# A change to a kernel

A Trainium2 kernel in Tile for eight cores. Each change is traced through the code before it is run; then its result is given, and at the end why.

## The inputs

From the reference program:

~~~python
kernel_name = 'mk_adj_preln_d2_adj_512_ff51d0'
_drawn_inputs = setup_float32
def setup_float32(seed: int = 0):
    np.random.seed(seed)
    _w = jnp.asarray
    def _rec_inputs():
        import jax
        import jax.numpy as jnp
        _gk = jax.random.key(0)
        x = -0.000125 + 0.9999 * jax.random.normal(jax.random.fold_in(_gk, 1), (16, 1024, 512), jnp.float32)
        _a = jax.random.bernoulli(jax.random.fold_in(_gk, 2), 0.03125, (1024, 1024))
        _af = _a.astype(jnp.float32)
        adj = _af
        return x, adj
    x, adj = _rec_inputs()
    def _L0_gnn_setup():
        import jax, jax.numpy as jnp
        import numpy as np
        ALPHA = 0.2
        key = jax.random.key(0)
        k0, k1, k2, k3 = jax.random.split(key, 4)
        B, N, C, F = (64, 1024, 512, 512)
        x = jax.random.normal(k0, (B, N, C), dtype=jnp.float32)
        W = jax.random.normal(k1, (C, F), dtype=jnp.float32) * (1.414 / np.sqrt(C + F))
        a = jax.random.normal(k2, (2 * F, 1), dtype=jnp.float32) * (1.414 / np.sqrt(2 * F + 1))
        beta = jnp.ones((1,), dtype=jnp.float32)
        mask = (jax.random.uniform(k3, (N, N)) < 0.3).astype(jnp.float32)
        return {'x': x, 'W': W, 'a': a, 'beta': beta, 'mask': mask}
    _L0_gnn_all = _L0_gnn_setup()
    _L0_gnn_in = {k: v for k, v in _L0_gnn_all.items() if k in ('W', 'a', 'beta', )}
    del _L0_gnn_all
    def _L1_gnn_setup():
        import jax, jax.numpy as jnp
        import numpy as np
        B, N, D, O = (8, 4096, 512, 512)
        key = jax.random.key(0)
        k1, k2, k3, k4 = jax.random.split(key, 4)
        x = jax.random.normal(k1, (B, N, D), dtype=jnp.float32)
        adj = jax.random.uniform(k2, (N, N), dtype=jnp.float32)
        weight = jax.random.normal(k3, (D, O), dtype=jnp.float32) * 0.02
        bias = jax.random.normal(k4, (O,), dtype=jnp.float32) * 0.02
        return {'x': x, 'adj': adj, 'weight': weight, 'bias': bias}
    _L1_gnn_all = _L1_gnn_setup()
    _L1_gnn_in = {k: v for k, v in _L1_gnn_all.items() if k in ('weight', 'bias', )}
    del _L1_gnn_all
    return {
        "x": x,
        "adj": adj,
        "L0_gnn_W": _L0_gnn_in["W"],
        "L0_gnn_a": _L0_gnn_in["a"],
        "L0_gnn_beta": _L0_gnn_in["beta"],
        "L1_gnn_weight": _L1_gnn_in["weight"],
        "L1_gnn_bias": _L1_gnn_in["bias"],
    }
def setup_float32(seed=0):
    import zlib
    import numpy as np
    out = dict(_drawn_inputs(seed))
    spreads = {}
    factors = {'L0_gnn_a': 8.0, 'L1_gnn_bias': 8.0}
    for name, (base, spread) in spreads.items():
        noise = np.random.default_rng([zlib.crc32(name.encode()), seed]).standard_normal(out[name].shape)
        drawn = base * np.exp(spread * noise) if base else spread * noise
        out[name] = jnp.asarray(drawn.astype(out[name].dtype))
    for name, factor in factors.items():
        out[name] = (out[name] * factor).astype(out[name].dtype)
    return out
def setup_inputs():
    return {k: jnp.asarray(v).astype(jnp.bfloat16) for k, v in setup_float32(0).items()}
~~~

## The kernel

This version passes the check below.

~~~python
import concourse.bass as bass
import concourse.tile as tile
from concourse import mybir
from concourse.libnrt import (
    PhysicalAddress,
    get_dma_mask_from_physical,
    logical_to_physical_core_id,
)
from concourse.masks import make_identity
ACT = mybir.ActivationFunctionType
ALU = mybir.AluOpType
F32 = mybir.dt.float32
BF16 = mybir.dt.bfloat16
ENG = mybir.EngineType
P = 128
NT = 8
C = 512
KC = 4
EPS = 1e-5
SLOPE = 0.2
PR = {
    "ap": ["DVE", "DVE", "DVE", "POOL", "DVE", "POOL", "DVE", "POOL"],
    "va": ([0, 1] * 4, [0, 1] * 4),
    "prep": -209,
    "tail": 196,
    "xb": (517, 501),
    "ln": -432,
    "lnd": 157,
    "s1": 211,
    "h1": 374,
    "h1d": 178,
    "adj": -1301,
    "sm1": -1045,
    "sm1d": -122,
    "att1": -420,
    "l1": (0, -106, 312, 401),
    "ev": ["DVE", "ACT", "ACT", "DVE", "DVE", "DVE", "DVE", "DVE"],
    "h0": -343,
    "lm": ([0, 1, 0, 0, 0, 0, 0, 1], [0, 1, 0, 0, 1, 1, 1, 1]),
    "ue": ([1, 0, 0, 0, 0, 0, 0, 0], [0, 0, 0, 1, 0, 0, 0, 0]),
    "he": (["ACT", "DVE", "DVE", "ACT", "ACT", "DVE", "ACT", "DVE"], ["DVE", "DVE", "ACT", "ACT", "ACT", "DVE", "ACT", "ACT"]),
}
class Token:
    def __init__(self, res):
        self.res, self.left = res, 0
class Op:
    def __init__(self, eng, dur, prio, fn, deps, acq, use, lag=0.0):
        self.lag = lag
        self.eng, self.dur, self.prio, self.fn = eng, dur, prio, fn
        self.deps = [d for d in deps if d is not None]
        self.acq, self.use = acq, use
        self.end = None
class Plan:
    LAT = 0.13
    def __init__(self, slots):
        self.free = dict(slots)
        self.ops = []
    def token(self, res):
        return Token(res)
    def add(self, eng, dur, prio, fn, deps=(), acq=(), use=(), lag=0.0):
        op = Op(eng, dur, prio, fn, deps, list(acq), list(use), lag)
        for tk in op.use:
            tk.left += 1
        self.ops.append(op)
        return op
    def order(self):
        import heapq
        users = {}
        missing = {}
        for op in self.ops:
            missing[op] = len(op.deps)
            for d in op.deps:
                users.setdefault(d, []).append(op)
        ready_at = {op: 0.0 for op in self.ops}
        engines = {op.eng: 0.0 for op in self.ops}
        waiting = {e: [] for e in engines}
        for op in self.ops:
            if missing[op] == 0:
                waiting[op.eng].append(op)
        now, events, out, seq = 0.0, [], [], 0
        pending = []
        while len(out) < len(self.ops):
            for ev in [p for p in pending if p[0] <= now + 1e-9]:
                pending.remove(ev)
                self.free[ev[1]] += 1
            for e in engines:
                if engines[e] > now + 1e-9:
                    continue
                best = None
                for op in waiting[e]:
                    if ready_at[op] > now + 1e-9 or any(self.free[t.res] <= 0 for t in op.acq):
                        continue
                    if best is None or op.prio < best.prio:
                        best = op
                if best is None:
                    continue
                waiting[e].remove(best)
                for t in best.acq:
                    self.free[t.res] -= 1
                best.start, best.end = now, now + best.dur
                engines[e] = best.end
                heapq.heappush(events, best.end)
                out.append(best)
                for t in best.use:
                    t.left -= 1
                    t.last = max(getattr(t, "last", 0.0), best.end + best.lag)
                    if t.left == 0:
                        pending.append((t.last + self.LAT, t.res))
                        heapq.heappush(events, t.last + self.LAT)
                for u in users.get(best, ()):
                    missing[u] -= 1
                    lat = best.lag + (0.07 if u.eng == e else self.LAT)
                    ready_at[u] = max(ready_at[u], best.end + lat)
                    heapq.heappush(events, best.end + lat)
                    if missing[u] == 0:
                        waiting[u.eng].append(u)
            if len(out) == len(self.ops):
                break
            nxt = None
            while events:
                t = heapq.heappop(events)
                if t > now + 1e-9:
                    nxt = t
                    break
            assert nxt is not None, "no group can start"
            now = nxt
        self.span = max(op.end for op in self.ops)
        return out
def input_shard_spec():
    return {"x": (("core_a", "core_b", "hbm"), None, None)}
def kernel(tc: tile.TileContext, ins: dict, outs: list) -> None:
    nc = tc.nc
    x, adj, w0 = ins["x"], ins["adj"], ins["L0_gnn_W"]
    avec, beta = ins["L0_gnn_a"], ins["L0_gnn_beta"]
    w1, bias = ins["L1_gnn_weight"], ins["L1_gnn_bias"]
    out = outs[0]
    groups = [list(range(8))]
    from contextlib import ExitStack
    with ExitStack() as es:
        pool = lambda name, bufs=1, **kw: es.enter_context(tc.sbuf_pool(name=name, bufs=bufs, **kw))
        const = pool("const")
        persist = pool("persist")
        arena = pool("arena")
        arena2 = pool("arena2")
        small = pool("small", 6)
        dram = es.enter_context(tc.tile_pool(name="dram", bufs=1, space=bass.MemoryType.DRAM))
        s2d = dram.tile([2 * NT, P], F32, name="s2d")
        work = pool("work", 2)
        ps = es.enter_context(tc.psum_pool(name="ps", bufs=7))
        ps_s = es.enter_context(tc.psum_pool(name="ps_s", bufs=1))
        xg = [[persist.tile([P, 2, C], BF16, name=f"x{b}_{g}") for g in range(4)] for b in range(2)]
        xt = [[xg[b][t // 2][:, t % 2, :] for t in range(NT)] for b in range(2)]
        a_sb = const.tile([P, 2, 4], BF16, name="a_sb")
        beta_b = const.tile([P, 1], BF16, name="beta_b")
        w1s = const.tile([P, KC, C], BF16, name="w1s")
        bias_b = arena.tile([P, C], BF16, name="bias_b", offset=43008)
        biasm1 = const.tile([P, C], F32, name="biasm1")
        adjT = persist.tile([P, NT, 1024], BF16, name="adjT")
        hn2 = [[persist.tile([P, C], BF16, name=f"hn2{b}_{t}") for t in range(NT)] for b in range(2)]
        hnT = [[arena.tile([P, KC, 512], BF16, name=f"hnT{b}_{g}", offset=(2 * b + g) * 4096) for g in range(2)] for b in range(2)]
        wT = arena.tile([P, KC, 4, P], BF16, name="wT", offset=16384)
        w0s = arena.tile([P, KC, C], BF16, name="w0s", offset=36864)
        adjg = [arena2.tile([P, 2, 1024], BF16, name=f"adj{g}", offset=4096 * g) for g in range(4)]
        adjs = [adjg[t // 2][:, t % 2, :] for t in range(NT)]
        h = [
            [arena.tile([P, C], BF16, name=f"h0_{t}", offset=20480 + 1024 * t) for t in range(NT)],
            [arena2.tile([P, C], BF16, name=f"h1_{t}", offset=16384 + 1024 * t) for t in range(NT)],
        ]
        s28 = [arena.tile([P, 1024], F32, name="s28_0", offset=28672), arena2.tile([P, 1024], F32, name="s28_1", offset=24576)]
        s22 = [arena.tile([P, 1024], F32, name="s22_0", offset=32768), arena2.tile([P, 1024], F32, name="s22_1", offset=28672)]
        s1 = [const.tile([P, 2, NT], F32, name=f"s1_{b}") for b in range(2)]
        ident = const.tile([P, P], BF16, name="ident")
        mv1 = [const.tile([P, NT, 2], F32, name=f"mv1_{b}") for b in range(2)]
        identb = const.tile([P, P], BF16, name="identb")
        identf = arena.tile([P, P], F32, name="identf", offset=40960)
        mhalf = const.tile([P, 8], F32, name="mhalf")
        beta_f = const.tile([P, 1], F32, name="beta_f")
        v_sb = const.tile([P, KC, 2], BF16, name="v_sb")
        v2b = arena.tile([P, KC, P], BF16, name="v2b", offset=44032)
        N_L, N_P, N_PT = 3, 3, 4
        ring = {"L": (32768, 4096, N_L), "Pm": (32768 + 4096 * N_L, 2048, N_P), "PT": (32768 + 4096 * N_L + 2048 * N_P, 2048, N_PT)}
        turns = {k: 0 for k in ring}
        def rotating(kind, shape, dt):
            base, size, n = ring[kind]
            k = turns[kind]
            turns[kind] += 1
            return arena2.tile(shape, dt, name=f"{kind}{k}", offset=base + size * (k % n))
        pl = Plan({"bk": 7, "sps": 1, "hn": 3, "L": N_L, "Pm": N_P, "PT": N_PT, "t": 2, "r": 2, "u": 2, "x1p": 5, "yT": 2, "ost": 3})
        add, token = pl.add, pl.token
        def load(at, dst, srcap, prio):
            return add("IN%d" % prio, at, 0, lambda: nc.sync.dma_start(out=dst, in_=srcap))
        loads = []
        clock = [2.0]
        def queue(dst, srcap, us):
            clock[0] += us
            loads.append((dst, srcap))
            return add("IN%d" % len(loads), clock[0], 0, None)
        ld_x = [[None] * NT, [None] * NT]
        def load_x(b, g, n):
            for k in range(n):
                srcap = x[b, (2 * g + k * 2 // n) * P : (2 * g + (k + 1) * 2 // n) * P, :].rearrange("(t p) c -> p t c", p=P)
                o = queue(xg[b][g][:, k * 2 // n : (k + 1) * 2 // n, :], srcap, 0.78 / n)
                for t in range(k * 2 // n, (k + 1) * 2 // n):
                    ld_x[b][2 * g + t] = o
        load_x(0, 0, 2)
        load_x(0, 1, 1)
        ld_w0 = queue(w0s[:], w0[:, :].rearrange("(k p) f -> p k f", p=P), 1.5)
        ld_a = queue(a_sb[:], avec[:, :].rearrange("(s p k) o -> p s (k o)", s=2, k=4), 0.05)
        load_x(0, 2, 1)
        load_x(0, 3, 1)
        ld_beta = queue(beta_b[:], beta[:].partition_broadcast(P), 0.05)
        ld_adj = []
        for g in range(4):
            o = queue(adjg[g][:], adj[2 * g * P : (2 * g + 2) * P, :].rearrange("(t p) m -> p t m", p=P), 1.55)
            ld_adj += [o, o]
        for g in range(4):
            load_x(1, g, 1)
        ld_bias = queue(bias_b[:], bias[:].partition_broadcast(P), 0.4)
        ld_w1 = queue(w1s[:], w1[:, :].rearrange("(k p) f -> p k f", p=P), 1.5)
        add("SP", clock[0] - 4.0, -2000, None)
        V = {}
        def mk_const():
            make_identity(nc, ident[:])
            nc.gpsimd.tensor_copy(identf[:], ident[:])
            nc.gpsimd.memset(mhalf[:], -0.5)
        o_const = add("POOL", 1.0, -1000, mk_const)
        o_beta = add("POOL", 0.2, -900, lambda: nc.gpsimd.tensor_copy(beta_f[:], beta_b[:]), [ld_beta])
        o_beta = add("POOL", 0.35, -900, lambda: nc.gpsimd.tensor_scalar(identb[:], ident[:], beta_f[:], 0.0, op0=ALU.mult, op1=ALU.add), [o_beta, o_const])
        o_bias = add("POOL", 1.45, 60, lambda: nc.gpsimd.tensor_scalar(biasm1[:], bias_b[:], -1.0, None, op0=ALU.add), [ld_bias])
        def prep_v():
            w0k = w0s.rearrange("p c (q k) -> p c k q", k=4)
            evs = []
            for ct in range(KC):
                tk = token("bk")
                def tr(ct=ct):
                    V["wtp", ct] = ps.tile([P, NT, P], BF16, tag="bank", name="bank")
                    for k in range(4):
                        nc.tensor.transpose(V["wtp", ct][:, k, :], w0k[:, ct, k, :], ident[:])
                o = add("PE", 0.4, -480 + ct, tr, [ld_w0, o_const], [tk], [tk])
                evs.append(add("ACT", 0.5, -480 + ct, lambda ct=ct: nc.scalar.copy(wT[:, ct], V["wtp", ct][:, 0:4, :]), [o], [], [tk]))
            tk = token("sps")
            def mmv():
                V["vps"] = ps_s.tile([P, KC, 2], F32, name="sps")
                for ct in range(KC):
                    for k in range(4):
                        nc.tensor.matmul(V["vps"][:, ct, :], lhsT=wT[:, ct, k, :], rhs=a_sb[:, :, k], start=(k == 0), stop=(k == 3))
            o = add("PE", 1.0, -470, mmv, evs + [ld_a], [tk], [tk])
            o1 = add("DVE", 0.1, -470, lambda: nc.vector.tensor_copy(v_sb[:], V["vps"][:]), [o], [], [tk])
            o2 = add("DVE", 0.4, -469, lambda: nc.vector.tensor_copy(v2b[:], v_sb[:, :, 1:2].to_broadcast([P, KC, P])), [o1])
            return o1, o2
        def stats(keys, srcs, prio, depss):
            n, key0, os_ = len(keys), keys[0], []
            for q, key in enumerate(keys):
                def f(q=q, key=key):
                    if q == 0:
                        if key0[0] == "ln1":
                            V[key0, "mvs"] = mv1[key0[1]][:, key0[2] : key0[2] + n, :]
                        else:
                            V[key0, "mvs"] = small.tile([P, n, 2], F32, name="mvs")
                    V[key, "mv"] = V[key0, "mvs"][:, q, :]
                    st = V[key, "st"] = small.tile([P, 6], F32, name="st")
                    nc.vector.bn_stats(st[:], srcs[q]())
                o = add("DVE", 0.61, prio, f, list(depss[q]) + os_[:1])
                def f2(key=key):
                    nc.vector.bn_aggr(V[key, "mv"], V[key, "st"][:])
                os_.append(add("DVE", 0.09, prio, f2, [o]))
            def f3():
                ve = V[key0, "ve"] = small.tile([P, n], F32, name="ve")
                nc.vector.tensor_scalar(ve[:], V[key0, "mvs"][:, :, 1], EPS, None, op0=ALU.add)
            o = add("DVE", 0.07, prio, f3, os_)
            def f4():
                rs = V[key0, "rss"] = small.tile([P, n], F32, name="rss")
                nc.gpsimd.tensor_tensor(rs[:], V[key0, "ve"][:], mhalf[:, 0:n], op=ALU.pow)
            o = add("POOL", 0.51, prio, f4, [o, o_const])
            def f5():
                nm = V[key0, "nms"] = small.tile([P, n], F32, name="nms")
                nc.vector.scalar_tensor_tensor(nm[:], V[key0, "mvs"][:, :, 0], -1.0, V[key0, "rss"][:], op0=ALU.mult, op1=ALU.mult)
                for q, key in enumerate(keys):
                    V[key, "rs"], V[key, "nmr"] = V[key0, "rss"][:, q : q + 1], nm[:, q : q + 1]
            return add("DVE", 0.07, prio, f5, [o])
        o_hnT = [[None] * NT, [None] * NT]
        def lh(b, t, k):
            return hnT[b][t // 4][:, k, (t % 4) * P : (t % 4 + 1) * P]
        def ln1(b, ts, prio, engs):
            keys = [("ln1", b, t) for t in ts]
            o = stats(keys, [lambda t=t: xt[b][t] for t in ts], prio, [[ld_x[b][t]] for t in ts])
            for k, t in enumerate(ts):
                ln1_tile(b, t, prio + k, engs[k], keys[k], o)
        def ln1_tile(b, t, prio, apply_eng, key, o):
            tkh = token("hn")
            def ap():
                hn = V[key, "hn"] = work.tile([P, C], BF16, name="hn", bufs=3)
                mv, rs, nm = V[key, "mv"], V[key, "rs"], V[key, "nmr"]
                if apply_eng == "ACT":
                    nc.scalar.activation(hn[:], xt[b][t], ACT.Identity, bias=nm, scale=rs)
                elif apply_eng == "POOL":
                    nc.gpsimd.tensor_scalar(hn[:], xt[b][t], rs, nm, op0=ALU.mult, op1=ALU.add)
                else:
                    nc.vector.tensor_scalar(hn[:], xt[b][t], rs, nm, op0=ALU.mult, op1=ALU.add)
            if b == 1:
                def ap():
                    hn = V[key, "hn"] = work.tile([P, C], BF16, name="hn", bufs=3)
                    nc.scalar.activation(hn[:], xt[b][t], ACT.Relu, bias=V[key, "nmr"], scale=V[key, "rs"])
                o = add("ACT", 0.72, prio, ap, [o], [tkh], [tkh])
                dst = hnT[b][t // 4][:, :, (t % 4) * P : (t % 4 + 1) * P]
                o_hnT[b][t] = add("SP", 1.16, prio, lambda: nc.sync.dma_start_transpose(out=dst, in_=V[key, "hn"][:]), [o], [], [tkh], lag=2.0)
                return
            o = add(apply_eng, {"ACT": 0.72, "POOL": 0.65, "DVE": 0.33}[apply_eng], prio, ap, [o], [tkh], [tkh])
            tk = token("bk")
            def tr():
                tp = V[key, "tp"] = ps.tile([P, NT, P], BF16, tag="bank", name="bank")
                for k in range(KC):
                    nc.tensor.transpose(tp[:, k, :], V[key, "hn"][:, k * P : (k + 1) * P], ident[:])
            o = add("PE", 0.3, prio, tr, [o, o_const], [tk], [tk, tkh])
            dst = hnT[b][t // 4][:, :, (t % 4) * P : (t % 4 + 1) * P]
            o_hnT[b][t] = add("ACT", 0.49, prio, lambda: nc.scalar.activation(dst, V[key, "tp"][:, 0:4, :], ACT.Relu), [o], [], [tk])
        def smm(b, prio, ov1, ov2):
            oo = []
            for g in range(2):
                tk = token("bk")
                def f(g=g):
                    sp = V["s2", b, g] = ps.tile([P, 512], F32, tag="bank", name="bank")
                    for k in range(KC):
                        nc.tensor.matmul(sp[:], lhsT=v2b[:, k, :], rhs=hnT[b][g][:, k, :], start=(k == 0), stop=(k == KC - 1))
                o = add("PE", 1.06, prio + g, f, o_hnT[b][4 * g : 4 * g + 4] + [ov2], [tk], [tk])
                oo.append(add("ACT", 0.5, prio + g, lambda g=g: nc.scalar.mul(s22[b][:, g * 512 : (g + 1) * 512], V["s2", b, g][:], SLOPE), [o], [], [tk]))
                oo.append(add("DVE", 0.6, prio + g, lambda g=g: nc.vector.tensor_scalar(s28[b][:, g * 512 : (g + 1) * 512], V["s2", b, g][:], 1.0 - SLOPE, None, op0=ALU.mult), [o], [], [tk]))
            oo += scol(b, prio + 2, ov1, 1)[1]
            return oo
        def scol(b, prio, ov1, n):
            tk, o = token("sps"), []
            for t in range(NT):
                def f(t=t):
                    if t == 0:
                        V["s1", b] = ps_s.tile([P, NT, 2], F32, name="sps")
                    for k in range(KC):
                        nc.tensor.matmul(V["s1", b][:, t, 0:n], lhsT=lh(b, t, k), rhs=v_sb[:, k, 0:n], start=(k == 0), stop=(k == KC - 1))
                o.append(add("PE", 0.25, prio, f, [o_hnT[b][t], ov1] + o[:1], [tk] if t == 0 else [], [tk]))
            o1 = add("DVE", 0.08, prio, lambda: nc.vector.tensor_copy(s1[b][:, 0], V["s1", b][:, :, 0]), o, [], [tk])
            o2 = add("DVE", 0.08, prio, lambda: nc.vector.tensor_scalar(s1[b][:, 1], V["s1", b][:, :, 0], SLOPE, None, op0=ALU.mult), o, [], [tk])
            if n == 1:
                return o, [o1, o2]
            def f():
                V["s2c"] = arena.tile([P, 2, NT], F32, name="s2c", offset=41984)
                nc.vector.tensor_scalar(V["s2c"][:, 0], V["s1", b][:, :, 1], 1.0 - SLOPE, None, op0=ALU.mult)
            o3 = add("DVE", 0.08, prio, f, o, [], [tk])
            o4 = add("DVE", 0.08, prio, lambda: nc.vector.tensor_scalar(V["s2c"][:, 1], V["s1", b][:, :, 1], SLOPE, None, op0=ALU.mult), [o3], [], [tk])
            return [o3, o4], [o1, o2]
        def smm_dram(b, prio, ov1):
            o, oo = scol(b, prio, ov1, 2)
            tk = token("bk")
            def f():
                V["s2t"] = ps.tile([2 * NT, P], F32, tag="bank", name="bank")
                nc.tensor.transpose(V["s2t"][:], V["s2c"].rearrange("p a t -> p (a t)"), identf[:])
            o = add("PE", 0.3, prio, f, o + [o_const], [tk], [tk])
            def f():
                V["s2r"] = arena.tile([2 * NT, P], F32, name="s2r", offset=41472)
                nc.scalar.copy(V["s2r"][:], V["s2t"][:])
            o = add("ACT", 0.2, prio, f, [o], [], [tk])
            o = add("SP", 0.38, prio, lambda: nc.sync.dma_start(out=s2d[:], in_=V["s2r"][:]), [o], lag=1.8)
            row = s2d[:, :].rearrange("(a t) p -> a (t p)", a=2)
            o_a = add("SP", 0.38, prio, lambda: nc.sync.dma_start(out=s28[b][:], in_=row[0].partition_broadcast(P)), [o], lag=3.0)
            o_b = add("SP", 0.38, prio, lambda: nc.sync.dma_start(out=s22[b][:], in_=row[1].partition_broadcast(P)), [o], lag=4.2)
            return oo + [o_a, o_b]
        o_h = [[None] * NT, [None] * NT]
        def hmm(b, t, prio, eng):
            tk = token("bk")
            def f():
                hp = V["hp", b, t] = ps.tile([P, C], F32, tag="bank", name="bank")
                for k in range(KC):
                    nc.tensor.matmul(hp[:], lhsT=lh(b, t, k), rhs=w0s[:, k, :], start=(k == 0), stop=(k == KC - 1))
            o = add("PE", 1.06, prio, f, [o_hnT[b][t], ld_w0], [tk], [tk])
            cp = nc.scalar.copy if eng == "ACT" else nc.vector.tensor_copy
            o_h[b][t] = add(eng, 0.5 if eng == "ACT" else 0.61, prio, lambda: cp(h[b][t][:], V["hp", b, t][:]), [o], [], [tk])
        def sm(b, i, prio, o_s, ev_eng):
            tkL, tkP, tkT, tkt = token("L"), token("Pm"), token("PT"), token("bk")
            if PR["lm"][b][i] == 1:
                def f():
                    L = V["L", b, i] = rotating("L", [P, 1024], F32)
                    nc.vector.tensor_scalar(L[:], s28[b][:], s1[b][:, 0, i : i + 1], s1[b][:, 1, i : i + 1], op0=ALU.add, op1=ALU.max)
                o = add("DVE", 0.72, prio + PR["prep"], f, o_s, [tkL], [tkL])
                o = add("POOL", 2.3, prio, lambda: nc.gpsimd.tensor_tensor(V["L", b, i][:], V["L", b, i][:], s22[b][:], op=ALU.add), [o])
            else:
                def f():
                    L = V["L", b, i] = rotating("L", [P, 1024], F32)
                    if PR["lm"][b][i] == 2:
                        nc.scalar.activation(L[:], s28[b][:], ACT.Identity, bias=s1[b][:, 0, i : i + 1])
                    else:
                        nc.gpsimd.tensor_scalar(L[:], s28[b][:], 1.0, s1[b][:, 0, i : i + 1], op0=ALU.mult, op1=ALU.add)
                if PR["lm"][b][i] == 2:
                    o = add("ACT", 1.05, prio + PR["prep"], f, o_s, [tkL], [tkL])
                else:
                    o = add("POOL", 1.12, prio + PR["prep"], f, o_s, [tkL], [tkL])
                def f():
                    L = V["L", b, i]
                    nc.vector.scalar_tensor_tensor(L[:], L[:], s1[b][:, 1, i : i + 1], s22[b][:], op0=ALU.max, op1=ALU.add)
                o = add("DVE", 1.2, prio, f, [o])
            def f():
                L = V["L", b, i]
                m = V["m", b, i] = small.tile([P, 1], F32, name="m")
                nc.vector.tensor_tensor_reduce(L[:], L[:], adjs[i], 1.0, -3.0e38, ALU.mult, ALU.max, m[:])
            o = add("DVE", 1.15, prio, f, [o, ld_adj[i]])
            def f():
                nm = V["nm", b, i] = small.tile([P, 1], F32, name="nm")
                nc.vector.tensor_scalar(nm[:], V["m", b, i][:], -1.0, None, op0=ALU.mult)
            o = add("DVE", 0.07, prio - 5, f, [o])
            def f():
                Pm = V["Pm", b, i] = rotating("Pm", [P, 1024], BF16)
                Z = V["Z", b, i] = small.tile([P, 1], F32, name="Z")
                nc.scalar.activation(Pm[:], V["L", b, i][:], ACT.Exp, bias=V["nm", b, i][:], accum_out=Z[:])
            o_e = add("ACT", 1.14, prio, f, [o], [tkP], [tkL, tkP])
            def f():
                blk = V["Pm", b, i][:, i * P : (i + 1) * P]
                nc.vector.scalar_tensor_tensor(blk, identb[:], V["Z", b, i][:], blk, op0=ALU.mult, op1=ALU.add)
            o_d = add("DVE", 0.27, prio - 5, f, [o_e, o_beta])
            def f():
                rz = V["rz", b, i] = small.tile([P, 1], F32, name="rz", bufs=10)
                nc.vector.reciprocal(rz[:], V["Z", b, i][:])
            o_rz = add("DVE", 0.08, prio - 4, f, [o_e])
            if ev_eng == "SP":
                def f():
                    PT = V["PT", b, i] = rotating("PT", [P, NT, P], BF16)
                    nc.sync.dma_start_transpose(out=PT[:], in_=V["Pm", b, i][:])
                return add("SP", 1.18, prio - 5, f, [o_d], [tkT], [tkP, tkT], lag=2.0), o_rz, tkT
            def f():
                tp = V["tp", b, i] = ps.tile([P, NT, P], BF16, tag="bank", name="bank")
                for j in range(NT):
                    nc.tensor.transpose(tp[:, j, :], V["Pm", b, i][:, j * P : (j + 1) * P], ident[:])
            o = add("PE", 0.55, prio - 5, f, [o_d, o_const], [tkt, tkT], [tkt, tkP])
            def f():
                PT = V["PT", b, i] = rotating("PT", [P, NT, P], BF16)
                (nc.scalar.copy if ev_eng == "ACT" else nc.vector.tensor_copy)(PT[:], V["tp", b, i][:])
            o = add(ev_eng, 0.91 if ev_eng == "ACT" else 0.61, prio - 5, f, [o], [], [tkt, tkT])
            return o, o_rz, tkT
        o_hn2 = [[None] * NT, [None] * NT]
        o_x1b = [[None] * NT, [None] * NT]
        o_att = [[None] * NT, [None] * NT]
        def att(b, i, prio, smr, pe_prio=None):
            o_pt, o_rz, tkT = smr
            tkm, tkt, tkr, tku, tkx = token("bk"), token("t"), token("r"), token("u"), token("x1p")
            def f():
                zp = V["zp", b, i] = ps.tile([P, C], F32, tag="bank", name="bank")
                for j in range(NT):
                    nc.tensor.matmul(zp[:], lhsT=V["PT", b, i][:, j, :], rhs=h[b][j][:], start=(j == 0), stop=(j == NT - 1))
            o_att[b][i] = o = add("PE", 2.12, pe_prio if pe_prio is not None else prio, f, [o_pt] + o_h[b], [tkm], [tkm, tkT])
            def f():
                t_ = V["t", b, i] = work.tile([P, C], F32, name="t_")
                nc.scalar.activation(t_[:], V["zp", b, i][:], ACT.Exp, scale=V["rz", b, i][:])
            o1 = add("ACT", 0.58, prio, f, [o, o_rz], [tkt], [tkm, tkt])
            def f():
                r_ = V["r", b, i] = work.tile([P, C], F32, name="r_")
                nc.scalar.activation(r_[:], V["zp", b, i][:], ACT.Relu, scale=V["rz", b, i][:])
            o2 = add("ACT", 0.58, prio, f, [o, o_rz], [tkr], [tkm, tkr])
            va = PR["va"][b][i] and not PR["ue"][b][i]
            if PR["ue"][b][i]:
                def f():
                    u_ = V["u", b, i] = work.tile([P, C], F32, name="u_")
                    nc.gpsimd.tensor_scalar(u_[:], V["t", b, i][:], 1.0, 0.0, op0=ALU.min, op1=ALU.max)
                o = add("POOL", 0.65, prio + PR["tail"], f, [o1], [tku], [tkt, tku])
                o = add("POOL", 1.13, prio + PR["tail"], lambda: nc.gpsimd.tensor_tensor(V["u", b, i][:], V["u", b, i][:], V["r", b, i][:], op=ALU.add), [o, o2], [], [tkr, tku])
            else:
                def f():
                    u_ = V["u", b, i] = work.tile([P, C], F32, name="u_")
                    su = None
                    if va:
                        su = V["su", b, i] = small.tile([P, 1], F32, name="su")[:]
                    nc.vector.scalar_tensor_tensor(u_[:], V["t", b, i][:], 1.0, V["r", b, i][:], op0=ALU.min, op1=ALU.add, accum_out=su)
                o = add("DVE", 0.67 if va else 0.61, prio + PR["tail"], f, [o1, o2], [tku], [tkt, tkr, tku])
            o_u = o
            def f():
                x1p = V["x1p", b, i] = work.tile([P, C], F32, name="x1p", bufs=5)
                nc.gpsimd.tensor_tensor(x1p[:], V["u", b, i][:], xt[b][i], op=ALU.add)
            o_x = add("POOL", 1.13, prio + PR["tail"], f, [o], [tkx], [tku, tkx])
            key = ("ln2", b, i)
            if va:
                pr = prio + PR["tail"]
                def f():
                    nm = V[key, "nmean"] = small.tile([P, 1], F32, name="nmean")
                    nc.vector.tensor_scalar(nm[:], V["su", b, i], -1.0 / C, mv1[b][:, i, 0:1], op0=ALU.mult, op1=ALU.subtract)
                o = add("DVE", 0.07, pr, f, [o_u])
                def f():
                    q = V[key, "ssq"] = small.tile([P, 1], F32, name="ssq")
                    nc.scalar.activation(hn2[b][i][:], V["x1p", b, i][:], ACT.Square, bias=V[key, "nmean"][:], accum_out=q[:])
                o = add("ACT", 0.72, pr, f, [o, o_x])
                def f():
                    ve = V[key, "ve"] = small.tile([P, 1], F32, name="ve")
                    nc.vector.tensor_scalar(ve[:], V[key, "ssq"][:], 1.0 / C, EPS, op0=ALU.mult, op1=ALU.add)
                o = add("DVE", 0.07, pr, f, [o])
                def f():
                    rs = V[key, "rst"] = small.tile([P, 1], F32, name="rss")
                    V[key, "rs"] = rs[:]
                    nc.gpsimd.tensor_tensor(rs[:], V[key, "ve"][:], mhalf[:, 0:1], op=ALU.pow)
                o = add("POOL", 0.51, pr, f, [o])
                def f():
                    nm = small.tile([P, 1], F32, name="nms")
                    V[key, "nmr"] = nm[:]
                    nc.vector.tensor_tensor(nm[:], V[key, "nmean"][:], V[key, "rs"], op=ALU.mult)
                o = add("DVE", 0.07, pr, f, [o])
            else:
                o = stats([key], [lambda: V["x1p", b, i][:]], prio + PR["tail"], [[o_x]])
            o_hn2[b][i] = add("ACT", 0.72, prio + PR["tail"], lambda: nc.scalar.activation(hn2[b][i][:], V["x1p", b, i][:], ACT.Relu, bias=V[key, "nmr"], scale=V[key, "rs"]), [o], [], [tkx])
            o_x1b[b][i] = add("POOL", 1.24, PR["xb"][b] + i, lambda: nc.gpsimd.tensor_tensor(xt[b][i], V["x1p", b, i][:], biasm1[:], op=ALU.add), [o_x, o_bias], [], [tkx])
        recv = [
            [arena.tile([P, 7, 2, C], BF16, name=f"recv0_{q}", offset=q * 14336) for q in range(4)],
            [arena2.tile([P, 7, 2, C], BF16, name=f"recv1_{q}", offset=q * 14336) for q in range(4)],
        ]
        ov = out[:, :, :].rearrange("(r b) (q t p) c -> b q p r t c", b=2, t=2, p=P)
        live = {}
        def open_coll(k):
            if k == 1:
                live.pop(0).close()
            live[k] = ExitStack()
            bufs = recv[0][0:3] if k == 0 else [recv[0][3]] + recv[1]
            V["c", k] = live[k].enter_context(tc.collective(replica_groups=groups, shared_outs=[r[:] for r in bufs], sems=3 if k == 0 else 10, alternate_barrier_sems=True))
        def flat(ap):
            return ap[:, 0, :] if ap.shape[1] == 1 else ap.rearrange("p t c -> p (t c)")
        def send(b, q, t0, nt, ch=None):
            cs = slice(0, C) if ch is None else slice(ch * 256, ch * 256 + 256)
            st, rv = V["ost", b, q, t0][:, 0:nt, cs], recv[b][q][:, :, t0 : t0 + nt, cs]
            if b == 0 and q < 3:
                c = V["c", 0]
                sem = c.sems[q]
            else:
                c = V["c", 1]
                sem = c.sems[8 if b == 0 else 2 * q + t0 + 2 * (ch or 0)]
            for arm in tc.SwitchCoreId([ENG.Pool, ENG.SP], n=256):
                base = arm.logical - arm.logical % 8
                rank = arm.logical % 8
                phys = lambda r: logical_to_physical_core_id(base + r, arm.node_id_4)
                if rank == 0:
                    c.wait_entry_barrier(synchronizes=[])
                    nc.sync.dma_start(out=ov[b, q, :, 0, t0 : t0 + nt, cs], in_=st)
                    total = sum(bin(get_dma_mask_from_physical(phys(r), phys(0))).count("1") for r in range(1, 8))
                    c.wait_inc(sem, total, acquire=[rv])
                    for t in range(nt):
                        nc.sync.dma_start(out=ov[b, q, :, 1:4, t0 + t, cs], in_=rv[:, 0:3, t])
                        nc.sync.dma_start(out=ov[b, q, :, 4:8, t0 + t, cs], in_=rv[:, 3:7, t])
                else:
                    dst = PhysicalAddress.from_phys(phys(0))
                    c.remote_dma(
                        flat(rv[:, rank - 1]),
                        flat(st),
                        remote_sem=sem,
                        pid=dst.pnc,
                        routing_id=dst.rid,
                        dma_engine_mask=get_dma_mask_from_physical(phys(rank), phys(0)),
                    )
        o_adjT = []
        def adj_t(j, prio):
            f = lambda: nc.sync.dma_start_transpose(out=adjT[:, :, j * P : (j + 1) * P], in_=adjs[j])
            o_adjT.append(add("SP", 1.18, prio, f, [ld_adj[j]], lag=2.0))
        o_open = [None, None]
        o_send = []
        def layer1(b, q, t0, nt, prio, halves=False):
            tky, tko = token("yT"), token("ost")
            n0, nn = q * 256 + t0 * P, nt * P
            ev = []
            for dh in range(2):
                tk = token("bk")
                def f(dh=dh):
                    yp = V["yp", b, q, t0, dh] = ps.tile([P, 2, 256], F32, tag="bank", name="bank")
                    for d2 in range(2):
                        d = 2 * dh + d2
                        for m in range(NT):
                            nc.tensor.matmul(yp[:, d2, 0:nn], lhsT=hn2[b][m][:, d * P : (d + 1) * P], rhs=adjT[:, m, n0 : n0 + nn], start=(m == 0), stop=(m == NT - 1))
                o = add("PE", 1.06 * nt, prio, f, o_hn2[b] + o_adjT, [tk] + ([tky] if dh == 0 else []), [tk])
                def f(dh=dh):
                    if dh == 0:
                        V["yT", b, q, t0] = work.tile([P, KC, 256], BF16, name="yT")
                    nc.scalar.copy(V["yT", b, q, t0][:, 2 * dh : 2 * dh + 2, 0:nn], V["yp", b, q, t0, dh][:, :, 0:nn])
                o = add("ACT", 0.07 + 0.21 * nt, prio - 500, f, [o] + ev, [], [tk, tky])
                ev.append(o)
            if halves:
                tks = token("ost")
                for ch in range(2):
                    tk = token("bk")
                    cs = slice(ch * 256, ch * 256 + 256)
                    def f(ch=ch, cs=cs):
                        op = V["op", b, q, t0, ch] = ps.tile([P, C], F32, tag="bank", name="bank")
                        for d in range(KC):
                            nc.tensor.matmul(op[:, 0:256], lhsT=V["yT", b, q, t0][:, d, 0:P], rhs=w1s[:, d, cs], start=(d == 0), stop=(d == KC - 1))
                    o = add("PE", 0.53, prio + 0.5 + 0.1 * ch, f, ev + [ld_w1], [tk], [tk, tky])
                    def f(ch=ch, cs=cs):
                        if ch == 0:
                            V["ost", b, q, t0] = work.tile([P, 2, C], BF16, name="ost", bufs=3)
                        nc.vector.tensor_tensor(V["ost", b, q, t0][:, 0, cs], V["op", b, q, t0, ch][:, 0:256], xt[b][2 * q + t0][:, cs], op=ALU.add)
                    o = add("DVE", 0.36, prio - 500, f, [o, o_x1b[b][2 * q + t0]], [tks] if ch == 0 else [], [tk, tks])
                    o = add("POOL", 0.3, prio - 2000, lambda ch=ch: send(b, q, t0, 1, ch), [o, o_open[1]], [], [tks], lag=2.9)
                    o_send.append(o)
                    add("OUT", 1.5, prio, None, [o])
                return
            fin = []
            for t in range(nt):
                tk = token("bk")
                def f(t=t):
                    op = V["op", b, q, t0 + t] = ps.tile([P, C], F32, tag="bank", name="bank")
                    for d in range(KC):
                        nc.tensor.matmul(op[:], lhsT=V["yT", b, q, t0][:, d, t * P : (t + 1) * P], rhs=w1s[:, d, :], start=(d == 0), stop=(d == KC - 1))
                o = add("PE", 1.06, prio + 0.5, f, ev + [ld_w1], [tk], [tk, tky])
                def f(t=t):
                    if t == 0:
                        V["ost", b, q, t0] = work.tile([P, 2, C], BF16, name="ost", bufs=3)
                    nc.vector.tensor_tensor(V["ost", b, q, t0][:, t, :], V["op", b, q, t0 + t][:], xt[b][2 * q + t0 + t], op=ALU.add)
                fin.append(add("DVE", 0.66, prio - 500, f, [o, o_x1b[b][2 * q + t0 + t]] + fin, [tko] if t == 0 else [], [tk, tko]))
            o = add("POOL", 0.3, prio - 2000, lambda: send(b, q, t0, nt), fin + [o_open[0 if b == 0 and q < 3 else 1]], [], [tko], lag=1.7 + 2.4 * nt)
            o_send.append(o)
            add("OUT", 2.9 * nt, prio, None, [o])
        ln1(0, [0], -500, PR["ap"][0:1])
        ln1(0, [1], -499, PR["ap"][1:2])
        ov1, ov2 = prep_v()
        for g in range(1, 4):
            ln1(0, [2 * g, 2 * g + 1], -500 + 2 * g, PR["ap"][2 * g : 2 * g + 2])
        os0 = smm(0, -400, ov1, ov2)
        for t in range(NT):
            hmm(0, t, PR["h0"] + t, PR["he"][0][t])
        for i in range(NT):
            att(0, i, 10 * i, sm(0, i, 10 * i, os0, "SP"))
        for g in range(2):
            ln1(1, range(4 * g, 4 * g + 4), PR["ln"] + PR["lnd"] * g, [""] * 4)
        os1 = smm_dram(1, PR["s1"], ov1)
        for t in range(NT):
            hmm(1, t, PR["h1"] + PR["h1d"] * t, PR["he"][1][t])
        for t in range(NT):
            adj_t(t, PR["adj"] + t)
        o_open[0] = add("POOL", 0.3, -1000, lambda: open_coll(0), o_att[0] + o_h[0] + o_h[1] + os0 + os1 + o_adjT, lag=3.0)
        sm1 = [sm(1, i, PR["sm1"] + PR["sm1d"] * i, os1, PR["ev"][i]) for i in range(NT)]
        for i in range(NT):
            att(1, i, 150 + i, sm1[i], pe_prio=PR["att1"] + 10 * i)
        for q in range(3):
            layer1(0, q, 0, 2, 300 + PR["l1"][q])
        o_open[1] = add("POOL", 0.3, -1000, lambda: open_coll(1), o_att[1] + o_h[1] + o_send, lag=3.0)
        layer1(0, 3, 0, 2, 300 + PR["l1"][3])
        for q in range(4):
            for t in range(2):
                layer1(1, q, t, 1, 500 + 2 * q + t, q == 3 and t == 1)
        order = pl.order()
        for dst, srcap in loads:
            nc.sync.dma_start(out=dst, in_=srcap)
        with tc.manual_schedule(engines={ENG.PE, ENG.DVE, ENG.Activation, ENG.Pool, ENG.SP}):
            for op in order:
                if op.fn is not None:
                    op.fn()
            live.pop(1).close()
~~~

## The check

Each version is built for the chip and then run in the instruction-level simulator with its race detector on. The run must end, and the outputs must be finite and agree with the reference within bounds. A version can fail by a data race, a semaphore race, a deadlock, NaN or inf, wrong values, a read of memory that it has not written, or a refusal by the build. The simulator fills memory that was never written with NaN and refuses most reads of bytes that still belong to an earlier tile. Tile gives a tile its slot at its first write; tiles of one tag take their slots in the order in which the code first writes them, while other ready work may be reordered; a deadlock over slots is found when the kernel is built.

## Change 1, to the kernel above

~~~diff
--- before.py
+++ after.py
@@ -19,26 +19,28 @@
 EPS = 1e-5
 SLOPE = 0.2
 PR = {
-    "ap": ["DVE", "DVE", "DVE", "POOL", "DVE", "POOL", "DVE", "POOL"],
-    "va": ([0, 1] * 4, [0, 1] * 4),
-    "prep": -209,
-    "tail": 196,
-    "xb": (517, 501),
-    "ln": -432,
-    "lnd": 157,
-    "s1": 211,
-    "h1": 374,
-    "h1d": 178,
-    "adj": -1301,
-    "sm1": -1045,
-    "sm1d": -122,
-    "att1": -420,
-    "l1": (0, -106, 312, 401),
-    "ev": ["DVE", "ACT", "ACT", "DVE", "DVE", "DVE", "DVE", "DVE"],
-    "h0": -343,
-    "lm": ([0, 1, 0, 0, 0, 0, 0, 1], [0, 1, 0, 0, 1, 1, 1, 1]),
-    "ue": ([1, 0, 0, 0, 0, 0, 0, 0], [0, 0, 0, 1, 0, 0, 0, 0]),
-    "he": (["ACT", "DVE", "DVE", "ACT", "ACT", "DVE", "ACT", "DVE"], ["DVE", "DVE", "ACT", "ACT", "ACT", "DVE", "ACT", "ACT"]),
+    "early": (0, 1),
+    "part": 150,
+    "ap": ["ACT", "POOL", "DVE", "POOL", "POOL", "POOL", "ACT", "POOL"],
+    "va": ([0, 0, 0, 1, 0, 0, 0, 0], [0, 1, 0, 1, 1, 1, 0, 0]),
+    "prep": -678,
+    "tail": 143,
+    "xb": (1220, 465),
+    "ln": -234,
+    "lnd": 309,
+    "s1": 363,
+    "h1": -855,
+    "h1d": 1483,
+    "adj": -1364,
+    "sm1": -225,
+    "sm1d": -1016,
+    "att1": -414,
+    "l1": (106, 447, 357, 482),
+    "ev": ["DVE", "DVE", "DVE", "ACT", "DVE", "ACT", "ACT", "DVE"],
+    "h0": 141,
+    "lm": ([2, 0, 1, 0, 0, 1, 2, 2], [0, 1, 1, 2, 1, 2, 0, 1]),
+    "ue": ([1, 0, 1, 0, 0, 0, 0, 0], [0, 0, 1, 0, 0, 0, 1, 0]),
+    "he": (["DVE", "ACT", "ACT", "ACT", "ACT", "ACT", "ACT", "ACT"], ["ACT", "DVE", "ACT", "DVE", "DVE", "ACT", "DVE", "ACT"]),
 }
 class Token:
     def __init__(self, res):
@@ -203,11 +205,10 @@
                 for t in range(k * 2 // n, (k + 1) * 2 // n):
                     ld_x[b][2 * g + t] = o
         load_x(0, 0, 2)
-        load_x(0, 1, 1)
+        for g in range(1, 4):
+            load_x(0, g, 1)
         ld_w0 = queue(w0s[:], w0[:, :].rearrange("(k p) f -> p k f", p=P), 1.5)
         ld_a = queue(a_sb[:], avec[:, :].rearrange("(s p k) o -> p s (k o)", s=2, k=4), 0.05)
-        load_x(0, 2, 1)
-        load_x(0, 3, 1)
         ld_beta = queue(beta_b[:], beta[:].partition_broadcast(P), 0.05)
         ld_adj = []
         for g in range(4):
@@ -551,6 +552,13 @@
             o_adjT.append(add("SP", 1.18, prio, f, [ld_adj[j]], lag=2.0))
         o_open = [None, None]
         o_send = []
+        def f_acc(b, q, t0, dh, m, n0, nn):
+            if m == 0:
+                V["yp", b, q, t0, dh] = ps.tile([P, 2, 256], F32, tag="bank", name="bank")
+            yp = V["yp", b, q, t0, dh]
+            for d2 in range(2):
+                d = 2 * dh + d2
+                nc.tensor.matmul(yp[:, d2, 0:nn], lhsT=hn2[b][m][:, d * P : (d + 1) * P], rhs=adjT[:, m, n0 : n0 + nn], start=(m == 0), stop=(m == NT - 1), skip_group_check=True)
         def layer1(b, q, t0, nt, prio, halves=False):
             tky, tko = token("yT"), token("ost")
             n0, nn = q * 256 + t0 * P, nt * P
@@ -558,17 +566,22 @@
             for dh in range(2):
                 tk = token("bk")
                 def f(dh=dh):
-                    yp = V["yp", b, q, t0, dh] = ps.tile([P, 2, 256], F32, tag="bank", name="bank")
-                    for d2 in range(2):
-                        d = 2 * dh + d2
-                        for m in range(NT):
-                            nc.tensor.matmul(yp[:, d2, 0:nn], lhsT=hn2[b][m][:, d * P : (d + 1) * P], rhs=adjT[:, m, n0 : n0 + nn], start=(m == 0), stop=(m == NT - 1))
-                o = add("PE", 1.06 * nt, prio, f, o_hn2[b] + o_adjT, [tk] + ([tky] if dh == 0 else []), [tk])
+                    for m in range(NT):
+                        f_acc(b, q, t0, dh, m, n0, nn)
+                if b == 0 and q in PR["early"]:
+                    o = None
+                    for m in range(NT):
+                        first = m == 0
+                        o = add("PE", 0.133 * nt, (prio if m == NT - 1 else PR["part"] + 40 * q + 10 * dh + m), lambda m=m, dh=dh: f_acc(b, q, t0, dh, m, n0, nn), [o_hn2[b][m], o] + o_adjT, [tk] if first else [], [tk])
+                    o_pe = o
+                else:
+                    o_pe = add("PE", 1.06 * nt, prio, f, o_hn2[b] + o_adjT, [tk] + ([tky] if dh == 0 else []), [tk])
+                o = o_pe
                 def f(dh=dh):
                     if dh == 0:
                         V["yT", b, q, t0] = work.tile([P, KC, 256], BF16, name="yT")
                     nc.scalar.copy(V["yT", b, q, t0][:, 2 * dh : 2 * dh + 2, 0:nn], V["yp", b, q, t0, dh][:, :, 0:nn])
-                o = add("ACT", 0.07 + 0.21 * nt, prio - 500, f, [o] + ev, [], [tk, tky])
+                o = add("ACT", 0.07 + 0.21 * nt, prio - 500, f, [o] + ev, [tky] if dh == 0 and b == 0 and q in PR["early"] else [], [tk, tky])
                 ev.append(o)
             if halves:
                 tks = token("ost")
~~~

### Trace

1. The diff, hunk by hunk.
 - `PR`: new keys `"early": (0, 1)` and `"part": 150`. New engine choices (`ap`, `ev`, `he`), path choices (`va`, `lm`, `ue`) and priorities. Touches work, small and bank tags through emission order.
 - Loads: all of `x[0]` is queued before `w0s` and `a_sb`. The DMA issue order changes, and with it the load times that the planner uses.
 - New helper `f_acc`: allocates `yp` `[P, 2, 256]` F32 at `m == 0`, then issues two matmuls (d2 = 0, 1) for that m, with `skip_group_check=True`.
 - `layer1`: loop nest becomes m outside, d2 inside. For b = 0, q in (0, 1) the eight m steps become separate PE ops. The `yT` token moves to the ACT copy for these.

2. `PR` lists. Each of `ap`, `ev`, both `lm`, both `ue`, both `va` and both `he` has eight entries, so indices 0..7 are in range. `lm` = 2 is now used: `nc.scalar.activation(L[:], s28[b][:], ACT.Identity, bias=s1[b][:, 0, i : i + 1])`. Both tensors are SBUF F32 `[P, 1024]` and the bias is a `[P, 1]` SBUF column. `s1` and `s28` are both listed in `o_s`, which the op depends on. The following DVE op takes L with `op0=ALU.max, op1=ALU.add`, giving max(s28 + s1, 0.2·s1) + s22, the same formula as path 0. Legal and written before it is read.

3. `ap` = "ACT" for tiles 0 and 6: `nc.scalar.activation(hn[:], xt[b][t], ACT.Identity, bias=nm, scale=rs)`. `nm` and `rs` are set in `f5` and `f4`, upstream of `o`. "POOL" reads SBUF only. `he` and `ev` name only ACT and DVE, which may both read PSUM. Closed.

4. `va` and `ue`. For b = 0: `va` is set only at i = 3, `ue` at 0 and 2. For b = 1: `va` at 1, 3, 4, 5, `ue` at 2 and 6; no overlap. Where `va` is 0, `stats` runs on `V["x1p", b, i]` with dependency `o_x`, and `V[key, "nmr"]`, `V[key, "rs"]` are set by `f5`. In the `va` branch `su` is written by the DVE op with `accum_out=su`. Closed.

5. Load order. `w0s` is read by `prep_v` and `hmm` through `ld_w0`; moving its DMA later leaves these reads ordered behind it, because Tile tracks the write of `w0s` against the reads. `a_sb` likewise. The sync queue holds no wait before these loads. Closed.

6. Slots with partial accumulation. Early tiles hold up to 2 × 2 = 4 of 7 banks from the first m until the ACT copy. Question: can this starve `att`, which feeds `o_hn2`? Three banks remain for `zp`, `tp` and others, and each of those is released by ops that do not need an early bank. The planner would also stop on `assert nxt is not None` if no op could start. It emits each acquisition after the release uses, so first writes of tag `bank` come in an order whose predecessors have readers already emitted. No cycle appears in the printed lines.

7. The `yT` token. In the early path the first ACT copy has `[tky]` as acquisition and all the later users list `tky`; the tile is first written there (`if dh == 0`). For dh = 1, `[o] + ev` makes its copy follow the first copy. Consistent: two slots, acquisition at first write. The lambdas bind `m=m, dh=dh`; `b, q, t0, n0, nn` belong to the call and do not change. Closed.

8. The dependencies of the early steps: `[o_hn2[b][m], o] + o_adjT`. Each step waits for its own `hn2` tile and the preceding step, with all of `adjT`. `layer1(0, ...)` is called after all `att(0, i)`, so `o_hn2[0][m]` is filled in. Reads are of written bytes.

9. The bank contents in `f_acc`. `yp` takes 2 × 256 × 4 = 2048 bytes, exactly one bank per partition. Batch 0 has nn = 256: d2 = 0 covers columns 0..255, d2 = 1 columns 256..511, both over all 128 partitions. Question: do two groups open at once in this bank keep their sums? The Trainium skill's PSUM page states that a matmul with the start flag clears the written-bits of the whole 2 KiB bank on the quadrants it writes, not just its own columns, and that a later matmul without it overwrites where the bit is clear.

10. By hand, b = 0, q = 0, dh = 0.
 - m = 0, d2 = 0: `start=(m == 0)` is true. All bits cleared, columns 0..255 receive term 0, their bits set.
 - m = 0, d2 = 1: start is true again. All 512 bits cleared, columns 256..511 receive term 0, their bits set. Columns 0..255 still hold term 0 but their bits are now clear.
 - m = 1, d2 = 0: start is false and bits are clear, so term 1 overwrites term 0. Bits set.
 - m = 1, d2 = 1: bits are set, so term 1 is added.
 - m = 4: both halves add.
 - m = 7: stop is true, both add.
 Result: the d2 = 1 half holds terms 0..7; the d2 = 0 half holds terms 1..7.

11. Did the earlier nest have this? There d2 was outside and m inside: the d2 = 0 group ended at m = 7 before d2 = 1 issued its start. Clearing bits left the data, and nothing more was accumulated in columns 0..255. So the fault comes with the new nest.

12. Scope. The `else` path also uses the helper: `for m in range(NT): f_acc(b, q, t0, dh, m, n0, nn)`. So every `layer1` call is affected, early or not, both batches. With nt = 1, nn = 128: columns 0..127 and 256..383 lie in the same bank, so the same clear happens. PE order is program order, so the loss does not depend on the schedule.

13. Could the builder refuse the interleaving? `skip_group_check=True` is passed on each matmul; by its name it turns off the group check. The operands are unchanged in shape and type. No refusal is shown by the lines. The lost data is finite, so no NaN either: the overwritten columns were written at m = 0.

14. Size of the error. The missing term is rows 0..127 of the node sum, for d = 0 and d = 2, that is 256 of 512 features. `adj` has density 0.03125, so a full sum has about 32 neighbours and the missing part about 4. `hn2` is a ReLU of a normalised row, mean about 0.4, so yT is about 13 and the lost part about 1.6. Through weights of spread 0.02, the lost share over 256 features gives about 1.6 × 0.02 × 16 ≈ 0.5, against an output contribution of about 13 × 0.02 × 22.6 ≈ 6. An error near a tenth of the output's spread in almost every element is far beyond bf16 rounding.

15. Remaining places. The collectives, their semaphores and the `recv` overlays are untouched; `open_coll(0)` still waits for `o_att[0]`, `o_h`, `os0`, `os1`, `o_adjT`, and `open_coll(1)` for `o_att[1]`, `o_h[1]` and `o_send`. New priorities reorder only within those dependencies. The `small` pool, with 6 slots and no planner token, is a possible slot cycle under the new order: `rss` is live up to five times from `x1p` plus `ln1` groups. The `ln1` ops at about -500, -234 and 75 run early, against `ln2` at 143 and above, so they mostly do not coincide; this remains a lesser possibility.

16. Weighing. The second start in one bank drops term m = 0 from half of every accumulator on every schedule, with no error raised. A deadlock over `small` slots is only possible and would come first, at build, if it existed. The forecast is finite wrong values.

Verdict before the run: it gives wrong values (chance of passing: 3 in 100).

### Result

The version deadlocked.

~~~text
concourse.bass_interp.DeadlockException: Deadlock detected!
Tile L14_1298 (needed by I-1299, InstTensorScalarPtr from kernel.py::381) is waiting for a slot of tag 'offset=40960 bytes=4096 bufs=1 align_bytes=32' of pool 'arena2' (bufs=1); all of that tag's slots are held by L11_1198.
If the tiles on a line above must be live at the same time, raise bufs= for their tag or give some of them another tag.
If tiles on the same bytes must be live at the same time, give one of them other bytes, for example with offset= or a larger ring window.
Core 0, ins I-1309, InstTensorScalarPtr from kernel.py::415 deadlocked waiting for instruction I-1299, InstTensorScalarPtr from kernel.py::381 to start in instruction I-1309
Core 0, ins I-1310, InstTensorTensor from kernel.py::383 deadlocked waiting for instruction I-1299, InstTensorScalarPtr from kernel.py::381 to complete in instruction I-1310
Core 0, ins I-1312, InstTensorCopy from kernel.py::433 deadlocked waiting for instruction I-1309, InstTensorScalarPtr from kernel.py::415 to start in instruction I-1312
Core 0, ins I-1314, InstReciprocal from kernel.py::419 deadlocked waiting for instruction I-1312, InstTensorCopy from kernel.py::433 to start in instruction I-1314
Core 0, ins I-1316, InstTensorScalarPtr from kernel.py::381 deadlocked waiting for instruction I-1314, InstReciprocal from kernel.py::419 to start in instruction I-1316
Core 0, ins I-1318, InstTensorScalarPtr from kernel.py::406 deadlocked waiting for instruction I-1316, InstTensorScalarPtr from kernel.py::381 to start in instruction I-1318
Core 0, ins I-1319, InstTensorTensor from kernel.py::616 deadlocked waiting for instruction I-1318, InstTensorScalarPtr from kernel.py::406 to start in instruction I-1319
Core 0, ins I-1322, InstActivation from kernel.py::411 deadlocked waiting for instruction I-1318, InstTensorScalarPtr from kernel.py::406 to complete in instruction I-1322
[cut]
~~~

## Trying a fix

The message says L14 needs offset 40960, held by L11: `size * (k % n)` puts turns 11 and 14 in slot 2 of three. The planner only counts: once any L token is back, another L may start. The slots are reused by turn, though tokens return in any order. `"sm1": -225` with `"sm1d": -1016` and `"prep": -678` let later tiles overtake a started one. So I-1299 (line 381) likely precedes L11's remaining work in queue order; I-1309 (415) waits for it to start. The message is cut. A repair can bind each tile to the slot its own token received, without moving an op. Pm and PT share the slip. Hidden behind it, steps 9 to 12 hold: the second `start` in a bank loses a term.

~~~diff
--- before.py
+++ after.py
@@ -57,4 +57,5 @@
     def __init__(self, slots):
         self.free = dict(slots)
+        self.slots = {r: list(range(n)) for r, n in slots.items()}
         self.ops = []
     def token(self, res):
@@ -86,4 +87,5 @@
                 pending.remove(ev)
                 self.free[ev[1]] += 1
+                self.slots[ev[1]].append(ev[2])
             for e in engines:
                 if engines[e] > now + 1e-9:
@@ -100,4 +102,5 @@
                 for t in best.acq:
                     self.free[t.res] -= 1
+                    t.slot = self.slots[t.res].pop(0)
                 best.start, best.end = now, now + best.dur
                 engines[e] = best.end
@@ -108,5 +111,5 @@
                     t.last = max(getattr(t, "last", 0.0), best.end + best.lag)
                     if t.left == 0:
-                        pending.append((t.last + self.LAT, t.res))
+                        pending.append((t.last + self.LAT, t.res, t.slot))
                         heapq.heappush(events, t.last + self.LAT)
                 for u in users.get(best, ()):
@@ -183,9 +186,9 @@
         ring = {"L": (32768, 4096, N_L), "Pm": (32768 + 4096 * N_L, 2048, N_P), "PT": (32768 + 4096 * N_L + 2048 * N_P, 2048, N_PT)}
         turns = {k: 0 for k in ring}
-        def rotating(kind, shape, dt):
+        def rotating(kind, tk, shape, dt):
             base, size, n = ring[kind]
             k = turns[kind]
             turns[kind] += 1
-            return arena2.tile(shape, dt, name=f"{kind}{k}", offset=base + size * (k % n))
+            return arena2.tile(shape, dt, name=f"{kind}{k}", offset=base + size * tk.slot)
         pl = Plan({"bk": 7, "sps": 1, "hn": 3, "L": N_L, "Pm": N_P, "PT": N_PT, "t": 2, "r": 2, "u": 2, "x1p": 5, "yT": 2, "ost": 3})
         add, token = pl.add, pl.token
@@ -378,5 +381,5 @@
             if PR["lm"][b][i] == 1:
                 def f():
-                    L = V["L", b, i] = rotating("L", [P, 1024], F32)
+                    L = V["L", b, i] = rotating("L", tkL, [P, 1024], F32)
                     nc.vector.tensor_scalar(L[:], s28[b][:], s1[b][:, 0, i : i + 1], s1[b][:, 1, i : i + 1], op0=ALU.add, op1=ALU.max)
                 o = add("DVE", 0.72, prio + PR["prep"], f, o_s, [tkL], [tkL])
@@ -384,5 +387,5 @@
             else:
                 def f():
-                    L = V["L", b, i] = rotating("L", [P, 1024], F32)
+                    L = V["L", b, i] = rotating("L", tkL, [P, 1024], F32)
                     if PR["lm"][b][i] == 2:
                         nc.scalar.activation(L[:], s28[b][:], ACT.Identity, bias=s1[b][:, 0, i : i + 1])
@@ -407,5 +410,5 @@
             o = add("DVE", 0.07, prio - 5, f, [o])
             def f():
-                Pm = V["Pm", b, i] = rotating("Pm", [P, 1024], BF16)
+                Pm = V["Pm", b, i] = rotating("Pm", tkP, [P, 1024], BF16)
                 Z = V["Z", b, i] = small.tile([P, 1], F32, name="Z")
                 nc.scalar.activation(Pm[:], V["L", b, i][:], ACT.Exp, bias=V["nm", b, i][:], accum_out=Z[:])
@@ -421,5 +424,5 @@
             if ev_eng == "SP":
                 def f():
-                    PT = V["PT", b, i] = rotating("PT", [P, NT, P], BF16)
+                    PT = V["PT", b, i] = rotating("PT", tkT, [P, NT, P], BF16)
                     nc.sync.dma_start_transpose(out=PT[:], in_=V["Pm", b, i][:])
                 return add("SP", 1.18, prio - 5, f, [o_d], [tkT], [tkP, tkT], lag=2.0), o_rz, tkT
@@ -430,5 +433,5 @@
             o = add("PE", 0.55, prio - 5, f, [o_d, o_const], [tkt, tkT], [tkt, tkP])
             def f():
-                PT = V["PT", b, i] = rotating("PT", [P, NT, P], BF16)
+                PT = V["PT", b, i] = rotating("PT", tkT, [P, NT, P], BF16)
                 (nc.scalar.copy if ev_eng == "ACT" else nc.vector.tensor_copy)(PT[:], V["tp", b, i][:])
             o = add(ev_eng, 0.91 if ev_eng == "ACT" else 0.61, prio - 5, f, [o], [], [tkt, tkT])
@@ -559,5 +562,5 @@
             for d2 in range(2):
                 d = 2 * dh + d2
-                nc.tensor.matmul(yp[:, d2, 0:nn], lhsT=hn2[b][m][:, d * P : (d + 1) * P], rhs=adjT[:, m, n0 : n0 + nn], start=(m == 0), stop=(m == NT - 1), skip_group_check=True)
+                nc.tensor.matmul(yp[:, d2, 0:nn], lhsT=hn2[b][m][:, d * P : (d + 1) * P], rhs=adjT[:, m, n0 : n0 + nn], start=(m == 0 and d2 == 0), stop=(m == NT - 1), skip_group_check=True)
         def layer1(b, q, t0, nt, prio, halves=False):
             tky, tko = token("yT"), token("ost")
~~~

A token returns its slot only after all its users are emitted, so each new L, Pm or PT tile waits only for earlier instructions. Counts, bytes and planned order stay the same. One start per `yp` bank clears the bits once, so the other half's first term overwrites and the later seven add. The remaining risk is a tag of `small`, with six slots and no token, or `rz` with ten, filling later in this order; the x1p, Pm and PT tokens mostly bound these. Chance of passing: 72 in 100.

The patched version passed the check.

The run confirms that slots bound to tokens end the deadlock, and the outputs agree, though the patched version was not run on a chip. It cures the slot fault and keeps the planned order and the early layer-1 steps, so nothing is given up. The Pm and PT bindings and the single `start` were not tested alone; that the new nest with its second `start` loses a term rests on the PSUM rule, as no run showed it.

## Why change 1 failed

A count of free buffers guarantees that a new tile can start only if the buffer it takes is one that has come back. A tile put on a buffer still in use waits for the holder's last use, and that wait is a deadlock where the holder's remaining work stands behind the new tile's first write. `self.free` is refilled in completion order, while `k % n` follows the order of first writes; the two agree only while tiles release in turn. That rule follows from the printed planner and `rotating`. In the first kernel the same ring passed because its planned order never met an out-of-turn release that blocked.

On a chip. The build stops while the instructions are being ordered, so no program exists and nothing reaches a chip.

The trace in hindsight. Step 6 asked about slots for tag `bank` only, then concluded that "No cycle appears in the printed lines". No step visited `rotating`. It was assumed that a planner token stands for one particular buffer. Step 15's "New priorities reorder only within those dependencies" is true of the dependencies but leaves out the waits for ring buffers; the step suspected `small`, which the patched version leaves as it was.

The numbers favour overtaking, as the first kernel's already did (-1376 - 122i and -1167 - 122i against -1045 - 122i). In batch 1 a tile's first write now has priority -903 - 1016i and its later work -225 - 1016i, so tile i+1's first write (-1919 - 1016i) and later work (-1241 - 1016i) both outrank tile i's later work. The three `lm` paths also differ in duration.

Steps 9 to 12 found a second fault by the PSUM page of the Trainium skill: the second `start` costs the d2 = 0 half its m = 0 term. No run showed it, because the deadlock came first; so step 16's forecast of finite wrong values did not come about. The patched version does not have it: `start=(m == 0 and d2 == 0)`.

To carry over. When a change alters priorities or path choices in a planner that only counts free buffers, check that buffers chosen by `k % n` are still released in the order in which they were acquired, or else that the holder's remaining work never stands behind the new tile's first write.
